# A change to a kernel

A Trainium2 kernel in raw Bass. Each change is traced through the code before it is run; then its result is given, and at the end why.

## The inputs

The reference program's inputs, by name, type and shape:

~~~text
x: float32 [3125, 128]
src: int32 [53125]
dst: int32 [53125]
edge_attr_32: float32 [53125, 32]
L0_gnn_We: float32 [32, 128]
L0_gnn_be: float32 [128]
L0_gnn_Ws: float32 [128, 128]
L0_gnn_bs: float32 [128]
L0_gnn_Wd: float32 [128, 128]
L0_gnn_bd: float32 [128]
L0_gnn_T1: float32 [128, 128]
L0_gnn_tb1: float32 [128]
L0_gnn_T2: float32 [128, 128]
L0_gnn_tb2: float32 [128]
L0_gnn_Wpd: float32 [128, 128]
L0_gnn_bpd: float32 [128]
L0_gnn_Wpe: float32 [128, 128]
L0_gnn_bpe: float32 [128]
L0_gnn_P1: float32 [128, 128]
L0_gnn_pb1: float32 [128]
L0_gnn_P2: float32 [128, 128]
L0_gnn_pb2: float32 [128]
L0_gnn_P3: float32 [128, 128]
L0_gnn_pb3: float32 [128]
~~~

## The kernel

This version passes the check below.

~~~python
from contextlib import ExitStack
import concourse.bass as bass
from concourse import mybir
F32 = mybir.dt.float32
I32 = mybir.dt.int32
ALU = mybir.AluOpType
ACT = mybir.ActivationFunctionType
AX = mybir.AxisListType
P = 128
NODES, EDGES, EDIM = 3125, 53125, 32
TILES = 4
GROUPS = 4
GROUP = TILES * P
STEPS = -(-EDGES // (GROUPS * GROUP))
NG = STEPS * GROUPS
SHIFT = 30
WIN = 96
SLAB = GROUPS * SHIFT
SPAN = SLAB - SHIFT + WIN
LEFT = NG // 2 * SHIFT + WIN // 2 - (NG + 1) * GROUP * NODES // (2 * EDGES)
SLABS = STEPS + 1
SLOPE = 0.2
EPS = 1e-5
CHUNK = 512
PEEL = 3
TCHUNKS = -(-NODES // P)
TBANKS = -(-TCHUNKS // 4)
TROWS = TCHUNKS * P
LAST = SHIFT * (NG - 1)
OUT_ROWS = LAST + WIN
COLS = max(OUT_ROWS, LEFT + TROWS)
END = SLAB - SHIFT
NCH = -(-OUT_ROWS // CHUNK)
assert NODES + LEFT < OUT_ROWS
W_NAMES = ["WsT", "T1", "WdT", "T2T", "Wpe", "Wpd", "P1", "P2", "P3"]
W_FIRST = 2
B_NAMES = ["be", "bs", "bd", "tb2", "bpd", "bpe", "pb1", "pb2"]
def gnn_resnorm(nc, x, xT, srcT, dstT, eT, weights, WeT, bcols, brows, out):
    with ExitStack() as ctx:
        def sb(name, shape, dt=F32):
            return ctx.enter_context(nc.sbuf_tensor(name, shape, dt))
        def psum(name, shape):
            return ctx.enter_context(nc.psum_tensor(name, shape, F32))
        def sem(name):
            return ctx.enter_context(nc.semaphore(name))
        table_src = nc.dram_tensor("table_src", (TROWS, P), F32, kind="Internal").ap()
        table_dst = nc.dram_tensor("table_dst", (TROWS, P), F32, kind="Internal").ap()
        w_sb = sb("w_sb", [P, len(W_NAMES), P])
        wet_sb = sb("wet_sb", [P, EDIM])
        bc_sb = sb("bc_sb", [P, len(B_NAMES)])
        br_sb = sb("br_sb", [1, 2, P])
        xt_sb = sb("xt_sb", [P, COLS])
        tab = sb("tab", [P, TCHUNKS, P])
        dst_i = sb("dst_i", [P, NG * TILES], I32)
        dst_f = sb("dst_f", [P, NG * TILES])
        rel = sb("rel", [P, NG, TILES])
        base_f = sb("base_f", [P, NG])
        bad = sb("bad", [P, NG * TILES])
        badsum = sb("badsum", [P, 1])
        flag = sb("flag", [1, 1], I32)
        iota_f = sb("iota_f", [P, WIN])
        ident = sb("ident", [P, P])
        ones = sb("ones", [P, P])
        bsum = sb("bsum", [P, 2])
        bias = sb("bias", [P, 2, 3])
        w_neg = sb("w_neg", [P, 3, P])
        eps_sb = sb("eps_sb", [P, 1])
        w_src = sb("w_src", [P, P])
        w_dst = sb("w_dst", [P, P])
        w_msg = sb("w_msg", [P, P])
        c_rows = sb("c_rows", [P, P])
        deg_w = sb("deg_w", [P, P])
        idx = sb("idx", [P, 2, 2 * TILES], I32)
        xg = sb("xg", [P, GROUPS, GROUP])
        xgt = sb("xgt", [P, 2, GROUP])
        xspan = sb("xspan", [P, SPAN])
        oh = sb("oh", [P, GROUPS, TILES, WIN])
        ohsum = sb("ohsum", [P, GROUPS, WIN])
        lhs = sb("lhs", [P, GROUPS, GROUP])
        rhs = sb("rhs", [P, GROUPS, P])
        h_pre = sb("h_pre", [P, GROUP])
        h_sb = sb("h_sb", [P, 2, GROUP])
        acc = sb("acc", [P, 2, SPAN])
        slab = sb("slab", [P, 2, 2, SLAB])
        xslab = sb("xslab", [P, 2, SLAB])
        hid = sb("hid", [P, 2, 3, 2, SLAB])
        stats = sb("stats", [SLAB, 2, 6])
        mv = sb("mv", [SLAB, 2, 2])
        sd = sb("sd", [SLAB, 2])
        rstd = sb("rstd", [SLAB, 2])
        y_raw = sb("y_raw", [SLAB, 2, P])
        y_sb = sb("y_sb", [SLAB, 2, P])
        gsrc = sb("gsrc", [P, TILES], I32)
        gdst_i = sb("gdst_i", [P, TILES], I32)
        gdst = sb("gdst", [P, TILES])
        gpre = sb("gpre", [P, 2, P])
        goh = sb("goh", [P, CHUNK])
        giota = sb("giota", [P, CHUNK])
        full = sb("full", [P, 2, NCH * CHUNK])
        ps_t = psum("ps_t", [P, 4, GROUP])
        ps_h = psum("ps_h", [P, 2, GROUP])
        ps_m = psum("ps_m", [P, GROUP])
        ps_l = psum("ps_l", [P, GROUP])
        WINDOWS, TURNED, OHT = 0, 1, 2
        wfirst_in, wrest_in, b_in, dst_in = (sem(k) for k in ("wfirst_in", "wrest_in", "b_in", "dst_in"))
        xt_in = [sem(f"xt_in{k}") for k in range((TBANKS + 1) // 2)]
        iota_done, ident_zero, ident_done = sem("iota_done"), sem("ident_zero"), sem("ident_done")
        ones_done, acc_clear, bias_sum, bias_done = sem("ones_done"), sem("acc_clear"), sem("bias_sum"), sem("bias_done")
        wsrc_mm, wsrc_copied, c_mm, c_copied = sem("wsrc_mm"), sem("wsrc_copied"), sem("c_mm"), sem("c_copied")
        rest_mm, rest_copied, neg_done = sem("rest_mm"), sem("rest_copied"), sem("neg_done")
        ts_mm, ts_copied, ts_stored = sem("ts_mm"), sem("ts_copied"), sem("ts_stored")
        rel_step, bad_done, flag_mm, flag_done = sem("rel_step"), sem("bad_done"), sem("flag_mm"), sem("flag_done")
        idx_in = [sem(f"idx_in{h}") for h in range(2)]
        e_in = [sem(f"e_in{h}") for h in range(2)]
        gathered = [sem(f"gathered{g}") for g in range(GROUPS)]
        x_turned, x_copied = sem("x_turned"), sem("x_copied")
        span_ready, win_mm, win_ready = sem("span_ready"), sem("win_mm"), sem("win_ready")
        oh_ready, oh_turned, oht_ready, ohsum_ready = sem("oh_ready"), sem("oh_turned"), sem("oht_ready"), sem("ohsum_ready")
        pre_done, pre_added, h_ready = sem("pre_done"), sem("pre_added"), sem("h_ready")
        seg_done, acc_added, acc_moved = sem("seg_done"), sem("acc_added"), sem("acc_moved")
        slab_ready, xslab_ready, layer_mm, layer_act, stats_done, var_done, sd_done, rstd_done, y_ready, y_out = (
            [sem(f"{k}{lane}") for lane in range(2)] for k in (
                "slab_ready", "xslab_ready", "layer_mm", "layer_act", "stats_done", "var_done", "sd_done",
                "rstd_done", "y_ready", "y_out"))
        g_td_mm, g_td_copied, g_td_stored = sem("g_td_mm"), sem("g_td_copied"), sem("g_td_stored")
        g_in, g_dst, g_gath, g_pre = sem("g_in"), sem("g_dst"), sem("g_gath"), sem("g_pre")
        g_added, g_h, g_oh, g_mm, g_acc, g_clear, g_iota = (
            sem(k) for k in ("g_added", "g_h", "g_oh", "g_mm", "g_acc", "g_clear", "g_iota"))
        def W(name):
            return w_sb[:, W_NAMES.index(name), :]
        def B(name, n=1):
            k = B_NAMES.index(name)
            return bc_sb[:, k:k + n]
        def wait(eng, s, value):
            if not isinstance(value, int) or value > 0:
                eng.wait_ge(s, value)
        def after(i, g):
            return (i, g + 1) if g + 1 < GROUPS else (i + 1, 0)
        def chunks(b):
            return range(b * 4, min(b * 4 + 4, TCHUNKS))
        def store_bank(eng, table, b):
            c = slice(chunks(b).start, chunks(b).stop)
            return eng.dma_start(table[c.start * P:c.stop * P, :].rearrange("(c p) f -> p c f", p=P), tab[:, c, :])
        def xt_chunk(c):
            return xt_sb[:, LEFT + c * P:LEFT + (c + 1) * P]
        block = ctx.enter_context(nc.Block())
        @block.sync
        def _(sp):
            def load_idx(i, half):
                for g in (2 * half, 2 * half + 1):
                    wait(sp, gathered[g], 16 * TILES * i)
                c = (i * (GROUPS * TILES)) + half * 2 * TILES
                sp.dma_start(idx[:, half, :], srcT[:, bass.ds(c, 2 * TILES)]).then_inc(idx_in[half], 16)
            def load_e(i, half):
                wait(sp, pre_done, (i - 1) * GROUPS + 2 * half + 2)
                sp.dma_start(lhs[WIN:P, 2 * half:2 * half + 2, :],
                             eT[bass.ds(i * GROUPS + 2 * half, 2)].rearrange("n k c -> k n c")).then_inc(e_in[half], 16)
            def step(i):
                for half in range(2):
                    load_idx(i, half)
                    load_e(i, half)
            load_idx(0, 0)
            sp.dma_start(w_sb[:, 0:W_FIRST, :], weights[:, 0:W_FIRST, :]).then_inc(wfirst_in, 16)
            load_idx(0, 1)
            edges_of_xt = [0] + [LEFT + (k + 1) * 8 * P for k in range(len(xt_in) - 1)] + [COLS]
            for k in range(len(xt_in)):
                c = slice(edges_of_xt[k], edges_of_xt[k + 1])
                sp.dma_start(xt_sb[:, c], xT[:, c]).then_inc(xt_in[k], 16)
            load_e(0, 0)
            load_e(0, 1)
            for b in range(TBANKS):
                sp.wait_ge(ts_copied, b + 1)
                store_bank(sp, table_src, b).then_inc(ts_stored, 16)
            for i in range(1, PEEL):
                step(i)
            with sp.Fori(PEEL, STEPS) as i:
                step(i)
            sp.wait_ge(flag_done, 1)
            wrong = sp.value_load(flag[0:1, 0:1], min_val=0, max_val=NG * GROUP)
            with sp.If(wrong > 0):
                for b in range(TBANKS):
                    sp.wait_ge(g_td_copied, b + 1)
                    store_bank(sp, table_dst, b).then_inc(g_td_stored, 16)
                def general_group(n):
                    wait(sp, g_mm, n * (TILES * NCH))
                    sp.dma_start(gsrc[:, :], srcT[:, bass.ds(n * TILES, TILES)]).then_inc(g_in, 16)
                    sp.dma_start(lhs[WIN:P, 0, :], eT[n]).then_inc(g_in, 16)
                general_group(0)
                with sp.Fori(1, NG) as n:
                    general_group(n)
        @block.gpsimd
        def _(pool):
            bound, nothing = pool.alloc_register("bound"), pool.alloc_register("nothing")
            pool.reg_mov(nothing, 0)
            def gather(i, g, table):
                n = i * GROUPS + g
                wait(pool, pre_added, n - GROUPS + 1)
                if g % 2 == 0:
                    pool.wait_ge(idx_in[g // 2], (i + 1) * 16)
                pool.reg_add(bound, nothing, NODES - 1)
                for j in range(TILES):
                    col = (g % 2) * TILES + j
                    pool.indirect_dma_start(
                        out=xg[:, g, j * P:(j + 1) * P], out_offset=None, in_=table[:, :],
                        in_offset=bass.IndirectOffsetOnAxis(ap=idx[:, g // 2, col:col + 1], axis=0),
                        bounds_check=bound, oob_is_err=True).then_inc(gathered[g], 16)
            pool.memset(ident[:, :], 0.0).then_inc(ident_zero, 1)
            pool.iota(iota_f[:, :], [[1, WIN]], base=0, channel_multiplier=0,
                      allow_small_or_imprecise_dtypes=True).then_inc(iota_done, 1)
            pool.iota(base_f[:, :], [[SHIFT, NG]], base=0, channel_multiplier=0,
                      allow_small_or_imprecise_dtypes=True).then_inc(iota_done, 1)
            pool.wait_ge(ident_zero, 1)
            pool.affine_select(out=ident[:, :], in_=ident[:, :], compare_op=ALU.not_equal, fill=1.0,
                               base=0, pattern=[[-1, P]], channel_multiplier=1).then_inc(ident_done, 1)
            for g in range(GROUPS):
                gather(0, g, x)
            pool.wait_ge(ts_stored, 16 * TBANKS)
            for i in range(1, PEEL):
                for g in range(GROUPS):
                    gather(i, g, table_src)
            with pool.Fori(PEEL, STEPS) as i:
                for g in range(GROUPS):
                    gather(i, g, table_src)
            pool.wait_ge(flag_done, 1)
            wrong = pool.value_load(flag[0:1, 0:1], min_val=0, max_val=NG * GROUP)
            with pool.If(wrong > 0):
                pool.iota(giota[:, :], [[1, CHUNK]], base=0, channel_multiplier=0,
                          allow_small_or_imprecise_dtypes=True).then_inc(g_iota, 1)
                pool.wait_ge(g_td_stored, 16 * TBANKS)
                def general_gathers(n):
                    pool.wait_ge(g_in, (n + 1) * 32)
                    pool.wait_ge(g_dst, (n + 1) * 2)
                    wait(pool, g_h, n * TILES)
                    pool.reg_add(bound, nothing, TROWS - 1)
                    for side, table, index in ((0, table_src, gsrc), (1, table_dst, gdst_i)):
                        for j in range(TILES):
                            pool.indirect_dma_start(
                                out=xg[:, side, j * P:(j + 1) * P], out_offset=None, in_=table[:, :],
                                in_offset=bass.IndirectOffsetOnAxis(ap=index[:, j:j + 1], axis=0),
                                bounds_check=bound, oob_is_err=True).then_inc(g_gath, 16)
                general_gathers(0)
                with pool.Fori(1, NG) as n:
                    general_gathers(n)
        @block.tensor
        def _(pe):
            pe.wait_ge(wfirst_in, 16)
            pe.matmul(ps_m[:, 0:P], W("WsT"), W("T1"), start=True, stop=True).then_inc(wsrc_mm, 1)
            pe.wait_ge(wsrc_copied, 1)
            for b in range(TBANKS):
                pe.wait_ge(xt_in[b // 2], 16)
                wait(pe, ts_copied, b - 3)
                for c in chunks(b):
                    mm = pe.matmul(ps_t[:, b % 4, (c % 4) * P:(c % 4 + 1) * P], xt_chunk(c), w_src[:, :],
                                   start=True, stop=True)
                mm.then_inc(ts_mm, 1)
                if b == 0:
                    pe.wait_ge(b_in, 48)
                    pe.wait_ge(bias_sum, 2)
                    pe.wait_ge(ones_done, 1)
                    pe.matmul(ps_h[:, 0, 0:P], bsum[:, 1:2].to_broadcast([P, P]), W("T1"), start=True, stop=False)
                    pe.matmul(ps_h[:, 0, 0:P], ones[0:1, :], br_sb[0:1, 0, :], start=False, stop=True).then_inc(c_mm, 1)
                if b == 4:
                    pe.wait_ge(wrest_in, 16)
                    pe.matmul(ps_h[:, 1, P:2 * P], W("WdT"), W("T1"), start=True, stop=True)
                    pe.matmul(ps_h[:, 1, 2 * P:3 * P], W("T2T"), W("Wpe"), start=True, stop=True)
                    pe.matmul(ps_h[:, 1, 3 * P:4 * P], B("tb2").to_broadcast([P, P]), W("Wpe"), start=True, stop=True)
                    pe.matmul(ps_h[WIN:P, 1, 0:P], wet_sb[:, :], W("T1"), start=True, stop=True).then_inc(rest_mm, 1)
            pe.wait_ge(c_copied, 1)
            pe.wait_ge(rest_copied, 1)
            pe.wait_ge(ident_done, 1)
            pe.wait_ge(ts_copied, TBANKS)
            def windows(i):
                pe.wait_ge(span_ready, i + 1)
                wait(pe, win_ready, i)
                for g in range(GROUPS):
                    mm = pe.matmul(ps_t[0:WIN, WINDOWS, g * P:(g + 1) * P], xspan[:, g * SHIFT:g * SHIFT + WIN],
                                   w_dst[:, :], start=True, stop=True)
                mm.then_inc(win_mm, 1)
            def turn_one_hots(i, g):
                n = i * GROUPS + g
                pe.wait_ge(oh_ready, n + 1)
                wait(pe, oht_ready, n - 1)
                for j in range(TILES):
                    mm = pe.transpose(ps_t[0:WIN, OHT + g % 2, j * P:(j + 1) * P], oh[:, g, j, :], ident[:, :])
                mm.then_inc(oh_turned, 1)
            def turn(g):
                pe.wait_ge(gathered[g], 16 * TILES)
                wait(pe, x_copied, g)
                for j in range(TILES):
                    c = slice(j * P, (j + 1) * P)
                    mm = pe.transpose(ps_t[:, TURNED, c], xg[:, g, c], ident[:, :])
                mm.then_inc(x_turned, 1)
            def pre(i, g):
                n = i * GROUPS + g
                pe.wait_ge(oht_ready, n + 1)
                pe.wait_ge(win_ready, i + 1)
                pe.wait_ge(e_in[g // 2], (i + 1) * 16)
                wait(pe, pre_added, n - 1)
                x_rows = isinstance(i, int) and i == 0
                if x_rows:
                    pe.wait_ge(x_copied, g + 1)
                for j in range(TILES):
                    c = slice(j * P, (j + 1) * P)
                    mm = pe.matmul(ps_h[:, g % 2, c], lhs[:, g, c], rhs[:, g, :], start=True, stop=not x_rows)
                    if x_rows:
                        mm = pe.matmul(ps_h[:, g % 2, c], xgt[:, g % 2, c], w_src[:, :], start=False, stop=True)
                mm.then_inc(pre_done, 1)
            def seg(i, g):
                n = i * GROUPS + g
                pe.wait_ge(oh_ready, n + 1)
                wait(pe, acc_added, n)
                pe.wait_ge(h_ready, n + 1)
                for j in range(TILES):
                    mm = pe.matmul(ps_m[:, 0:WIN], h_sb[:, g % 2, j * P:(j + 1) * P], oh[:, g, j, :],
                                   start=(j == 0), stop=(j == TILES - 1))
                mm.then_inc(seg_done, 1)
            def layer(s, k, width=SLAB, lane=0):
                bank = ps_t[:, WINDOWS, :] if lane else ps_l[:, :]
                o = bank[:, 0:width]
                if k == 0:
                    wait(pe, var_done[lane], s)
                    pe.wait_ge(xslab_ready[lane], s + 1)
                    pe.wait_ge(slab_ready[lane], s + 1)
                    pe.matmul(o, W("Wpd"), xslab[:, lane, 0:width], start=True, stop=False)
                    pe.matmul(o, deg_w[:, :], slab[:, lane, 1, 0:width], start=False, stop=False)
                    pe.matmul(o, w_msg[:, :], slab[:, lane, 0, 0:width], start=False, stop=True).then_inc(layer_mm[lane], 1)
                elif k < 3:
                    pe.wait_ge(layer_act[lane], s * 3 + k)
                    pe.matmul(o, W(f"P{k}"), hid[:, lane, k - 1, 0, 0:width], start=True, stop=False)
                    pe.matmul(o, w_neg[:, k - 1, :], hid[:, lane, k - 1, 1, 0:width],
                              start=False, stop=True).then_inc(layer_mm[lane], 1)
                else:
                    o = bank[0:width, 0:P]
                    pe.wait_ge(layer_act[lane], s * 3 + 3)
                    pe.matmul(o, ones[0:1, 0:width], br_sb[0:1, 1, :], start=True, stop=False)
                    pe.matmul(o, xslab[:, lane, 0:width], ident[:, :], start=False, stop=False)
                    pe.matmul(o, hid[:, lane, 2, 0, 0:width], W("P3"), start=False, stop=False)
                    pe.matmul(o, hid[:, lane, 2, 1, 0:width], w_neg[:, 2, :], start=False, stop=True).then_inc(layer_mm[lane], 1)
            def step(i, k, last=False):
                for g in range(GROUPS):
                    if k == 0:
                        turn(g)
                    else:
                        pre(i, g)
                    if not (last and g == GROUPS - 1):
                        if g == GROUPS - 1:
                            windows(i + 1)
                        turn_one_hots(*after(i, g))
                    if k == 0:
                        pre(i, g)
                    if g >= 2 and k >= 1:
                        layer(i - 1, 2 * (g - 2))
                    if g >= 1:
                        seg(i, g - 1)
                    elif k >= 1:
                        seg(i - 1, GROUPS - 1)
                    if g >= 2 and k >= 1:
                        layer(i - 1, 2 * (g - 2) + 1)
            windows(0)
            turn_one_hots(0, 0)
            step(0, 0)
            pe.wait_ge(neg_done, 1)
            for i in range(1, PEEL):
                step(i, i)
            pe.wait_ge(bad_done, 1)
            pe.matmul(ps_t[0:1, TURNED, 0:1], badsum[:, :], ones[:, 0:1], start=True, stop=True).then_inc(flag_mm, 1)
            with pe.Fori(PEEL, STEPS - 1) as i:
                step(i, PEEL)
            step(STEPS - 1, PEEL, True)
            layer(STEPS - 1, 0, END)
            layer(STEPS - 1, 1, END)
            seg(STEPS - 1, GROUPS - 1)
            layer(STEPS - 1, 2, END)
            layer(0, 0, WIN, 1)
            layer(STEPS - 1, 3, END)
            for k in range(1, 4):
                layer(0, k, WIN, 1)
            pe.wait_ge(flag_done, 1)
            wrong = pe.value_load(flag[0:1, 0:1], min_val=0, max_val=NG * GROUP)
            with pe.If(wrong > 0):
                for b in range(TBANKS):
                    wait(pe, g_td_copied, b - 1)
                    for c in chunks(b):
                        mm = pe.matmul(ps_t[:, b % 2, (c % 4) * P:(c % 4 + 1) * P], xt_chunk(c), w_dst[:, :],
                                       start=True, stop=True)
                    mm.then_inc(g_td_mm, 1)
                pe.wait_ge(g_td_copied, TBANKS)
                def general_group(n):
                    pe.wait_ge(g_in, (n + 1) * 32)
                    for j in range(TILES):
                        m = n * TILES + j
                        wait(pe, g_h, m)
                        pe.matmul(ps_h[:, 0, 0:P], lhs[WIN:P, 0, j * P:(j + 1) * P], rhs[WIN:P, 0, :],
                                  start=True, stop=True).then_inc(g_pre, 1)
                        pe.wait_ge(g_h, m + 1)
                        for c in range(NCH):
                            q = m * NCH + c
                            wait(pe, g_acc, q)
                            pe.wait_ge(g_oh, q + 1)
                            pe.matmul(ps_t[:, 0, :], h_sb[:, 0, 0:P], goh[:, :], start=True, stop=True).then_inc(g_mm, 1)
                general_group(0)
                with pe.Fori(1, NG) as n:
                    general_group(n)
                with pe.Fori(0, STEPS) as s:
                    for k in range(4):
                        layer(s + STEPS, k)
                for k in range(4):
                    layer(2 * STEPS, k, WIN)
        @block.scalar
        def _(act):
            act.dma_start(dst_i[:, :], dstT).then_inc(dst_in, 16)
            act.dma_start(bc_sb[:, :], bcols).then_inc(b_in, 16)
            act.dma_start(br_sb[:, :, :], brows).then_inc(b_in, 16)
            act.dma_start(wet_sb[:, :], WeT).then_inc(b_in, 16)
            act.dma_start(w_sb[:, W_FIRST:, :], weights[:, W_FIRST:, :]).then_inc(wrest_in, 16)
            def copy_span(i):
                wait(act, win_mm, i)
                act.activation(xspan[:, :], xt_sb[:, bass.ds(i * SLAB, SPAN)], ACT.Copy).then_inc(span_ready, 1)
            def copy_windows(i):
                act.wait_ge(win_mm, i + 1)
                wait(act, pre_done, i * GROUPS)
                act.activation(rhs[0:WIN, :, :].rearrange("w g f -> w (g f)"), ps_t[0:WIN, WINDOWS, :],
                               ACT.Copy).then_inc(win_ready, 1)
            def copy_one_hots(i, g):
                n = i * GROUPS + g
                act.wait_ge(oh_turned, n + 1)
                wait(act, pre_done, n - GROUPS + 1)
                act.activation(lhs[0:WIN, g, :], ps_t[0:WIN, OHT + g % 2, :], ACT.Copy).then_inc(oht_ready, 1)
            def copy_turned(g):
                act.wait_ge(x_turned, g + 1)
                wait(act, pre_done, g - 1)
                act.activation(xgt[:, g % 2, :], ps_t[:, TURNED, :], ACT.Copy).then_inc(x_copied, 1)
            def copy_xslab(s, col, width=SLAB, lane=0):
                wait(act, layer_mm[lane], s * 4)
                act.activation(xslab[:, lane, 0:width], xt_sb[:, bass.ds(col, width)], ACT.Copy).then_inc(xslab_ready[lane], 1)
            def layer_out(s, k, width=SLAB, lane=0):
                act.wait_ge(layer_mm[lane], s * 4 + (k + 1))
                o = ps_t[:, WINDOWS, 0:width] if lane else ps_l[:, 0:width]
                act.activation(hid[:, lane, k, 0, 0:width], o, ACT.Relu, bias=bias[:, 0, k:k + 1])
                act.activation(hid[:, lane, k, 1, 0:width], o, ACT.Relu, bias=bias[:, 1, k:k + 1],
                               scale=-1.0).then_inc(layer_act[lane], 1)
            def deviation(s, width=SLAB, lane=0):
                act.wait_ge(var_done[lane], s + 1)
                act.activation(sd[0:width, lane:lane + 1], mv[0:width, lane, 1:2], ACT.Sqrt,
                               bias=eps_sb[0:width, :]).then_inc(sd_done[lane], 1)
            def store(s, row, width=SLAB, lane=0):
                act.wait_ge(y_ready[lane], s + 1)
                act.dma_start(out[bass.ds(row, width), :], y_sb[0:width, lane, :]).then_inc(y_out[lane], 16)
            def step(i, k, last=False):
                for g in range(GROUPS):
                    if k == 0:
                        copy_turned(g)
                    if not (last and g == GROUPS - 1):
                        if g == GROUPS - 1:
                            copy_windows(i + 1)
                        copy_one_hots(*after(i, g))
                    if g == 2 and not last:
                        copy_span(i + 1)
                    if g == 0 and k >= 2:
                        deviation(i - 2)
                    if g == 1 and k >= 2:
                        store(i - 2, (i - 2) * SLAB)
                    if g == 1 and k >= 1:
                        copy_xslab(i - 1, (i - 1) * SLAB)
                    if g == 2 and k >= 1:
                        layer_out(i - 1, 0)
                        layer_out(i - 1, 1)
                    if g == 3 and k >= 1:
                        layer_out(i - 1, 2)
            act.wait_ge(rest_mm, 1)
            act.activation(w_dst[:, :], ps_h[:, 1, P:2 * P], ACT.Copy)
            act.activation(w_msg[:, :], ps_h[:, 1, 2 * P:3 * P], ACT.Copy)
            act.activation(deg_w[:, :], ps_h[:, 1, 3 * P:4 * P], ACT.Copy)
            act.activation(rhs[WIN:P, :, :], ps_h[WIN:P, 1, None, 0:P].to_broadcast([EDIM, GROUPS, P]),
                           ACT.Copy).then_inc(rest_copied, 1)
            act.wait_ge(xt_in[0], 16)
            copy_span(0)
            copy_windows(0)
            copy_one_hots(0, 0)
            step(0, 0)
            for s in xt_in[1:]:
                act.wait_ge(s, 16)
            act.wait_ge(bias_done, 3)
            for i in range(1, PEEL):
                step(i, i)
            with act.Fori(PEEL, STEPS - 1) as i:
                step(i, PEEL)
            step(STEPS - 1, PEEL, True)
            copy_xslab(STEPS - 1, (STEPS - 1) * SLAB, END)
            copy_xslab(0, LAST, WIN, 1)
            deviation(STEPS - 2)
            layer_out(STEPS - 1, 0, END)
            store(STEPS - 2, (STEPS - 2) * SLAB)
            layer_out(STEPS - 1, 1, END)
            layer_out(STEPS - 1, 2, END)
            layer_out(0, 0, WIN, 1)
            layer_out(0, 1, WIN, 1)
            deviation(STEPS - 1, END)
            layer_out(0, 2, WIN, 1)
            store(STEPS - 1, (STEPS - 1) * SLAB, END)
            deviation(0, WIN, 1)
            store(0, LAST, WIN, 1)
            act.wait_ge(y_out[0], 16 * STEPS)
            act.wait_ge(y_out[1], 16)
            act.wait_ge(flag_done, 1)
            wrong = act.value_load(flag[0:1, 0:1], min_val=0, max_val=NG * GROUP)
            with act.If(wrong > 0):
                def general_slab(s, col, width=SLAB):
                    copy_xslab(s, col, width)
                    for k in range(3):
                        layer_out(s, k, width)
                    deviation(s, width)
                    store(s, col, width)
                with act.Fori(0, STEPS) as s:
                    general_slab(s + STEPS, s * SLAB)
                general_slab(2 * STEPS, LAST, WIN)
                act.wait_ge(y_out[0], 16 * (STEPS + SLABS))
        @block.vector
        def _(dve):
            dve.memset(ones[:, :], 1.0).then_inc(ones_done, 1)
            dve.memset(eps_sb[:, :], EPS)
            dve.memset(acc[:, :, :], 0.0).then_inc(acc_clear, 1)
            dve.wait_ge(iota_done, 2)
            dve.wait_ge(dst_in, 16)
            dve.tensor_scalar(dst_f[:, :], dst_i[:, :], float(LEFT), None, ALU.add).then_inc(rel_step, 1)
            dve.wait_ge(rel_step, 1)
            dve.tensor_tensor(rel[:, :, :], dst_f[:, :].rearrange("p (n j) -> p n j", j=TILES),
                              base_f[:, :, None].to_broadcast([P, NG, TILES]), ALU.subtract).then_inc(rel_step, 1)
            dve.wait_ge(wsrc_mm, 1)
            dve.tensor_copy(w_src[:, :], ps_m[:, 0:P]).then_inc(wsrc_copied, 1)
            dve.wait_ge(b_in, 48)
            dve.tensor_tensor(bsum[:, 0:1], B("be"), B("bs"), ALU.add).then_inc(bias_sum, 1)
            dve.wait_ge(bias_sum, 1)
            dve.tensor_tensor(bsum[:, 1:2], bsum[:, 0:1], B("bd"), ALU.add).then_inc(bias_sum, 1)
            dve.wait_ge(c_mm, 1)
            dve.tensor_copy(c_rows[:, :], ps_h[:, 0, 0:P]).then_inc(c_copied, 1)
            dve.wait_ge(c_copied, 1)
            for b in range(TBANKS):
                n = len(chunks(b))
                dve.wait_ge(ts_mm, b + 1)
                dve.tensor_tensor(tab[:, b * 4:b * 4 + n, :], ps_t[:, b % 4, 0:n * P].rearrange("p (c f) -> p c f", c=n),
                                  c_rows[:, None, :].to_broadcast([P, n, P]), ALU.add).then_inc(ts_copied, 1)
            def layer_constants():
                dve.tensor_tensor(bias[:, 0, 0:1], B("bpd"), B("bpe"), ALU.add).then_inc(bias_done, 1)
                dve.tensor_copy(bias[:, 0, 1:3], B("pb1", 2)).then_inc(bias_done, 1)
                dve.wait_ge(wrest_in, 16)
                dve.tensor_scalar(w_neg[:, :, :], w_sb[:, W_NAMES.index("P1"):, :], -SLOPE, None, ALU.mult).then_inc(neg_done, 1)
                dve.wait_ge(bias_done, 2)
                dve.tensor_scalar(bias[:, 1, :], bias[:, 0, :], -1.0, None, ALU.mult).then_inc(bias_done, 1)
            def count_bad():
                relv = rel[:, :, :].rearrange("p n j -> p (n j)")
                dve.tensor_scalar(bad[:, :], relv, 0.0, None, ALU.is_lt).then_inc(rel_step, 1)
                dve.wait_ge(rel_step, 3)
                dve.scalar_tensor_tensor(out=bad[:, :], in0=relv, scalar=float(WIN - 1), in1=bad[:, :],
                                         op0=ALU.is_gt, op1=ALU.add).then_inc(rel_step, 1)
                dve.wait_ge(rel_step, 4)
                dve.tensor_reduce(badsum[:, :], bad[:, :], AX.X, ALU.add).then_inc(bad_done, 1)
            def one_hots(i, g):
                n = i * GROUPS + g
                wait(dve, seg_done, n - GROUPS + 1)
                dve.tensor_tensor(
                    oh[:, g, :, :], iota_f[:, None, 0:WIN].to_broadcast([P, TILES, WIN]),
                    rel[:, bass.ds(n, 1), :].rearrange("p a j -> p (a j)")[:, :, None].to_broadcast([P, TILES, WIN]),
                    ALU.is_equal).then_inc(oh_ready, 1)
                dve.wait_ge(oh_ready, n + 1)
                dve.tensor_reduce(ohsum[:, g, :], oh[:, g, :, :].rearrange("p j w -> p w j"), AX.X,
                                  ALU.add).then_inc(ohsum_ready, 1)
            def hidden(i, g):
                n = i * GROUPS + g
                dve.wait_ge(pre_done, n + 1)
                dve.wait_ge(gathered[g], (i + 1) * (16 * TILES))
                wait(dve, h_ready, n)
                if isinstance(i, int) and i == 0:
                    dve.tensor_tensor(h_pre[:, :].rearrange("p (j f) -> p j f", j=TILES),
                                      ps_h[:, g % 2, :].rearrange("p (j f) -> p j f", j=TILES),
                                      c_rows[:, None, :].to_broadcast([P, TILES, P]), ALU.add).then_inc(pre_added, 1)
                else:
                    dve.tensor_tensor(h_pre[:, :], ps_h[:, g % 2, :], xg[:, g, :], ALU.add).then_inc(pre_added, 1)
                dve.wait_ge(pre_added, n + 1)
                wait(dve, seg_done, n - 1)
                dve.scalar_tensor_tensor(out=h_sb[:, g % 2, :], in0=h_pre[:, :], scalar=SLOPE, in1=h_pre[:, :],
                                         op0=ALU.mult, op1=ALU.max).then_inc(h_ready, 1)
            def add_sums(i, g, moves):
                n = i * GROUPS + g
                wait(dve, acc_moved, moves * 2)
                wait(dve, acc_added, n)
                dve.wait_ge(ohsum_ready, n + 1)
                o = g * SHIFT
                dve.tensor_tensor(acc[:, 1, o:o + WIN], acc[:, 1, o:o + WIN], ohsum[:, g, :], ALU.add)
                dve.wait_ge(seg_done, n + 1)
                dve.tensor_tensor(acc[:, 0, o:o + WIN], acc[:, 0, o:o + WIN], ps_m[:, 0:WIN], ALU.add).then_inc(acc_added, 1)
            def close_slab(s):
                dve.wait_ge(acc_added, (s + 1) * GROUPS)
                wait(dve, layer_mm[0], s * 4)
                dve.tensor_copy(slab[:, 0, :, :], acc[:, :, 0:SLAB]).then_inc(slab_ready[0], 1)
                dve.wait_ge(slab_ready[0], s + 1)
                dve.tensor_copy(acc[:, :, 0:SPAN - SLAB], acc[:, :, SLAB:SPAN]).then_inc(acc_moved, 1)
                dve.wait_ge(acc_moved, s * 2 + 1)
                dve.memset(acc[:, :, SPAN - SLAB:SPAN], 0.0).then_inc(acc_moved, 1)
            def hand_on(s, groups, col, width, lane=0):
                dve.wait_ge(acc_added, groups)
                wait(dve, layer_mm[lane], s * 4)
                dve.tensor_copy(slab[:, lane, :, 0:width], acc[:, :, col:col + width]).then_inc(slab_ready[lane], 1)
            def statistics(s, width=SLAB, lane=0):
                y = ps_t[0:width, WINDOWS, 0:P] if lane else ps_l[0:width, 0:P]
                dve.wait_ge(layer_mm[lane], s * 4 + 4)
                dve.bn_stats(stats[0:width, lane, :], y).then_inc(stats_done[lane], 1)
                dve.wait_ge(stats_done[lane], s + 1)
                dve.tensor_copy(y_raw[0:width, lane, :], y)
                dve.bn_aggr(mv[0:width, lane, :], stats[0:width, lane, :]).then_inc(var_done[lane], 1)
            def normalize(s, width=SLAB, lane=0):
                dve.wait_ge(sd_done[lane], s + 1)
                dve.reciprocal(rstd[0:width, lane:lane + 1], sd[0:width, lane:lane + 1]).then_inc(rstd_done[lane], 1)
                wait(dve, y_out[lane], s * 16)
                dve.wait_ge(rstd_done[lane], s + 1)
                dve.tensor_scalar(y_sb[0:width, lane, :], y_raw[0:width, lane, :], mv[0:width, lane, 0:1],
                                  rstd[0:width, lane:lane + 1], ALU.subtract, ALU.mult).then_inc(y_ready[lane], 1)
            def step(i, k, last=False):
                for g in range(GROUPS):
                    if not (last and g == GROUPS - 1):
                        one_hots(*after(i, g))
                    if g == 1 and k >= 2:
                        normalize(i - 2)
                    if g >= 1:
                        hidden(i, g - 1)
                    elif k >= 1:
                        hidden(i - 1, GROUPS - 1)
                    if g == 0 and k >= 2:
                        statistics(i - 2)
                    if g >= 2:
                        add_sums(i, g - 2, i)
                    elif k >= 1:
                        add_sums(i - 1, g + GROUPS - 2, i - 1)
                    if g == 1 and k >= 1:
                        close_slab(i - 1)
            dve.wait_ge(rel_step, 2)
            dve.wait_ge(acc_clear, 1)
            one_hots(0, 0)
            step(0, 0)
            layer_constants()
            count_bad()
            for i in range(1, PEEL):
                step(i, i)
            with dve.Fori(PEEL, STEPS - 1) as i:
                step(i, PEEL)
            step(STEPS - 1, PEEL, True)
            add_sums(STEPS - 1, GROUPS - 2, STEPS - 1)
            hand_on(STEPS - 1, NG - 1, 0, END)
            statistics(STEPS - 2)
            hidden(STEPS - 1, GROUPS - 1)
            normalize(STEPS - 2)
            add_sums(STEPS - 1, GROUPS - 1, STEPS - 1)
            hand_on(0, NG, END, WIN, 1)
            statistics(STEPS - 1, END)
            normalize(STEPS - 1, END)
            dve.wait_ge(flag_mm, 1)
            dve.tensor_copy(flag[:, :], ps_t[0:1, TURNED, 0:1]).then_inc(flag_done, 1)
            statistics(0, WIN, 1)
            normalize(0, WIN, 1)
            dve.wait_ge(flag_done, 1)
            wrong = dve.value_load(flag[0:1, 0:1], min_val=0, max_val=NG * GROUP)
            with dve.If(wrong > 0):
                for b in range(TBANKS):
                    n = len(chunks(b))
                    dve.wait_ge(g_td_mm, b + 1)
                    dve.tensor_copy(tab[:, b * 4:b * 4 + n, :].rearrange("p c f -> p (c f)"),
                                    ps_t[:, b % 2, 0:n * P]).then_inc(g_td_copied, 1)
                dve.memset(full[:, :, :], 0.0).then_inc(g_clear, 1)
                dve.wait_ge(g_clear, 1)
                dve.wait_ge(g_iota, 1)
                def general_group(n):
                    wait(dve, g_mm, n * (TILES * NCH))
                    dve.tensor_copy(gdst[:, :], dst_f[:, bass.ds(n * TILES, TILES)]).then_inc(g_dst, 1)
                    dve.tensor_copy(gdst_i[:, :], dst_i[:, bass.ds(n * TILES, TILES)]).then_inc(g_dst, 1)
                    dve.wait_ge(g_dst, (n + 1) * 2)
                    dve.wait_ge(g_gath, (n + 1) * (32 * TILES))
                    for j in range(TILES):
                        m = n * TILES + j
                        c = slice(j * P, (j + 1) * P)
                        dve.wait_ge(g_pre, m + 1)
                        dve.tensor_tensor(gpre[:, 0, :], ps_h[:, 0, 0:P], xg[:, 0, c], ALU.add).then_inc(g_added, 1)
                        dve.wait_ge(g_added, m * 2 + 1)
                        dve.tensor_tensor(gpre[:, 1, :], gpre[:, 0, :], xg[:, 1, c], ALU.add).then_inc(g_added, 1)
                        wait(dve, g_mm, m * NCH)
                        dve.wait_ge(g_added, m * 2 + 2)
                        dve.scalar_tensor_tensor(out=h_sb[:, 0, 0:P], in0=gpre[:, 1, :], scalar=SLOPE, in1=gpre[:, 1, :],
                                                 op0=ALU.mult, op1=ALU.max).then_inc(g_h, 1)
                        for k in range(NCH):
                            q = m * NCH + k
                            wait(dve, g_mm, q)
                            wait(dve, g_acc, q)
                            dve.tensor_scalar(goh[:, :], giota[:, :], float(CHUNK * k), gdst[:, j:j + 1],
                                              ALU.add, ALU.is_equal).then_inc(g_oh, 1)
                            dve.wait_ge(g_oh, q + 1)
                            part = slice(k * CHUNK, (k + 1) * CHUNK)
                            dve.tensor_tensor(full[:, 1, part], full[:, 1, part], goh[:, :], ALU.add)
                            dve.wait_ge(g_mm, q + 1)
                            dve.tensor_tensor(full[:, 0, part], full[:, 0, part], ps_t[:, 0, :], ALU.add).then_inc(g_acc, 1)
                general_group(0)
                with dve.Fori(1, NG) as n:
                    general_group(n)
                dve.wait_ge(g_acc, NG * TILES * NCH)
                def general_slab(s, col, width=SLAB):
                    dve.wait_ge(layer_mm[0], s * 4)
                    dve.tensor_copy(slab[:, 0, :, 0:width], full[:, :, bass.ds(col, width)]).then_inc(slab_ready[0], 1)
                    statistics(s, width)
                    normalize(s, width)
                with dve.Fori(0, STEPS) as s:
                    general_slab(s + STEPS, s * SLAB)
                general_slab(2 * STEPS, LAST, WIN)
def kernel(**inputs):
    import numpy as np
    import concourse.bacc as bacc
    from concourse.bass_utils import run_bass_kernel_spmd as run
    a = {k.replace("L0_gnn_", ""): np.ascontiguousarray(v) for k, v in inputs.items()}
    padded = NG * GROUP
    def edges(v, fill):
        full = np.full((padded,) + v.shape[1:], fill, v.dtype)
        full[:EDGES] = v
        return full.reshape((NG, P, TILES) + v.shape[1:])
    xT = np.zeros((P, COLS), a["x"].dtype)
    xT[:, LEFT:LEFT + NODES] = a["x"].T
    a["WsT"], a["WdT"], a["T2T"] = a["Ws"].T, a["Wd"].T, a["T2"].T
    arrays = {
        "x": a["x"],
        "xT": xT,
        "srcT": edges(a["src"], 0).transpose(1, 0, 2).reshape(P, -1),
        "dstT": edges(a["dst"], NODES).transpose(1, 0, 2).reshape(P, -1),
        "eT": edges(a["edge_attr_32"], 0).transpose(0, 3, 2, 1).reshape(NG, EDIM, GROUP),
        "weights": np.stack([a[k] for k in W_NAMES], axis=1),
        "WeT": a["We"].T,
        "bcols": np.stack([a[k] for k in B_NAMES], axis=1),
        "brows": np.stack([a["tb1"], a["pb3"]])[None],
    }
    nc = bacc.Bacc("TRN2", target_bir_lowering=False, num_devices=1)
    feed, args = {}, []
    for name, v in arrays.items():
        feed[f"in_{name}"] = np.ascontiguousarray(v)
        args.append(nc.dram_tensor(f"in_{name}", v.shape, mybir.dt.from_np(v.dtype), kind="ExternalInput").ap())
    args.append(nc.dram_tensor("out_rows", (OUT_ROWS, P), F32, kind="ExternalOutput").ap())
    gnn_resnorm(nc, *args)
    r = run(nc, [feed], core_ids=[0])
    return r.results[0]["out_rows"][LEFT:LEFT + NODES]
~~~

## The check

Each version is built for the chip and then run in the instruction-level simulator with its race detector on. The run must end, and the outputs must be finite and agree with the reference within bounds. A version can fail by a data race, a semaphore race, a deadlock, NaN or inf, wrong values, a read of memory that it has not written, or a refusal by the build. The simulator fills memory that was never written with NaN and refuses most reads of bytes that still belong to an earlier tile. The race detector takes semaphore waits and drains, with what follows from them, as order. Queue order serves between TensorE's matmuls and transposes, except in the row-tile case below; on another engine it does not order a compute instruction's write after an earlier compute instruction's read, whatever the distance. It also counts as data races, when nothing orders them, two engines on one PSUM bank and 32-partition quadrant, reads included; two matmuls from different row tiles of one tiling mode into one bank and quadrant; and two Pool instructions in which different Q7 cores both read or both write the same 16 partitions, the cores being counted from each operand's start partition. A wait on an engine's compute instruction covers its earlier compute instructions. Most reads of SBUF or PSUM bytes last written under another tensor's name are refused, padding included.

## Change 1, to the kernel above

~~~diff
--- before.py
+++ after.py
@@ -378,6 +378,7 @@
             pe.wait_ge(flag_done, 1)
             wrong = pe.value_load(flag[0:1, 0:1], min_val=0, max_val=NG * GROUP)
             with pe.If(wrong > 0):
+                pe.wait_ge(var_done[1], 1)
                 for b in range(TBANKS):
                     wait(pe, g_td_copied, b - 1)
                     for c in chunks(b):
@@ -549,7 +550,7 @@
                 dve.tensor_scalar(bias[:, 1, :], bias[:, 0, :], -1.0, None, ALU.mult).then_inc(bias_done, 1)
             def count_bad():
                 relv = rel[:, :, :].rearrange("p n j -> p (n j)")
-                dve.tensor_scalar(bad[:, :], relv, 0.0, None, ALU.is_lt).then_inc(rel_step, 1)
+                dve.tensor_scalar(bad[:, :], relv, 1000.0, None, ALU.is_lt).then_inc(rel_step, 1)
                 dve.wait_ge(rel_step, 3)
                 dve.scalar_tensor_tensor(out=bad[:, :], in0=relv, scalar=float(WIN - 1), in1=bad[:, :],
                                          op0=ALU.is_gt, op1=ALU.add).then_inc(rel_step, 1)
~~~

### Trace

1. Hunk one: inside PE's `If(wrong > 0)`, a new `pe.wait_ge(var_done[1], 1)` stands before the matmuls into `ps_t[:, b % 2, ...]`. Hunk two: the first comparison of `count_bad` becomes `rel < 1000.0`. It touches `bad`, `badsum`, `flag` and all `If` branches.

2. Sizes: STEPS = 26, NG = 104, LEFT = 1608 - 1581 = 27, LAST = 3090, OUT_ROWS = 3186, COLS = 3227, NCH = 7, TCHUNKS = 25, TBANKS = 7. With the windowed path correct, every `rel` is in 0..95; padding gives 3125 + 27 - 3090 = 62. Each entry counts 1 and none counts 2. Each partition sums 416 and the flag is 53248. Does that exceed `max_val=NG * GROUP`? It equals it, and is exact in fp32. All five engines take the general branch.

3. Can the new wait hang? `statistics(0, WIN, 1)` increments `var_done[1]` on DVE before DVE's `If`; its inputs, `layer(0, 3, WIN, 1)`, precede PE's `If`. It is met.

4. What does it protect? Bank 0 of `ps_t` is read by `bn_stats` and `tensor_copy(y_raw...)`, both ahead of the incrementing `bn_aggr`, so the wait covers them. ACT's lane 1 reads are covered by `layer_act[1]` at 3. Bank 1 was read by the flag copy, closed by `flag_done`. Bank b reuse waits `g_td_copied >= b - 1`, exactly the copy of b - 2.

5. DVE overwrites `tab`, last read by the `table_src` stores. Is that ordered? Pool waited `ts_stored >= 112` before gathers of i >= 1, and DVE waited on those `gathered` counts. Closed. Pool waits `g_td_stored >= 112`, the full total of seven stores, before reading `table_dst`.

6. Group 0: SP writes `gsrc` and `lhs[WIN:P, 0, :]` after `flag_done`; DVE had then waited `pre_done` at 104, so PE's reads of `lhs` are over. `g_in` reaches 32 only with both DMAs. Pool needs `g_dst >= 2`; its overwritten `xg` slots 0 and 1 were read by `hidden` before `flag_done`. Eight gathers give 128 = 32 * TILES. Indices reach 3125, below 3200, and the zero column of `xt_sb` makes that row finite.

7. Middle group n = 50: SP waits `g_mm >= 1400`. The last of those matmuls follows `g_h` 200, which follows all gathers and every `g_pre`, so `gsrc` and `lhs` are free. DVE's same wait implies the `goh` reads of `gdst` finished through `g_oh`. `gdst_i` is free because `g_gath` was waited. Pool waits `g_h >= 200` before touching `xg`. Last group n = 103: `g_mm` ends at 2912, `g_gath` at 13312.

8. Inner loop: PE writes `ps_h[:, 0, 0:P]` after `g_h >= m`, hence after DVE's read, and that also frees `gpre`. `h_sb` waits `g_mm >= 7m`. `goh` waits `g_mm >= q` and `g_acc >= q`; the latter covers the earlier `full[:, 1]` read of `goh`. PE writes bank 0 after `g_acc >= q`. The row tile at 96 writes only `ps_h`, read by DVE before the next write. Bank conflict question closed.

9. Values: the edge term plus `table_src` with `c_rows` plus `table_dst` gives the preactivation. `gdst` includes LEFT; padding lands at column 3152, outside the returned rows 27..3151. Counts per edge partition are contracted by `deg_w`, as in the windows.

10. Slabs: main lane 0 leaves `slab_ready`, `xslab_ready` and `var_done` at 26, `layer_mm` at 104. General s = 26 starts with those values. DVE waits 104, ACT waits 104, PE needs 27 readies. Is `y_raw` or `mv` rewritten over an earlier DVE read? PE's layer needs `xslab_ready`, issued by ACT after `store(s - 1)` waited `y_ready`; closed. `y_sb` waits `y_out[0] >= 16s`.

11. Output rows: the main stores were awaited on both lanes. General rows 3000..3119 and 3090..3185 overlap, but the last `normalize` waits `y_out[0] >= 832`, before its store. The final wait is 16 * 53 = 848, matching 26 + 27 stores. Slab 25 reads columns to 3119, inside `xt_sb` and `full`.

12. The riskiest new access is the general PE write into `ps_t` bank 0 after lane 1 statistics; `pe.wait_ge(var_done[1], 1)` closes it. The general branch otherwise balances in counts and order. The remaining doubt is the flag at its stated maximum. The forecast is a pass.

Verdict before the run: it passes the check (chance of passing: 86 in 100).

### Result

The version passed the check.

## Why change 1 passed

A near version failed with a data race:

~~~text
PsumBankConflict: PSUM bank conflict (core 0): DVE READ(ps_t) and the earlier PE WRITE(ps_t) both use PSUM bank 0, partitions 0-31, and nothing orders them: the earlier instruction is PE instruction #1718 and engine DVE is only synchronized with PE instructions through #1714.
Prior Instruction I-1080 :  PE Matmult out=[dt.float32@ps_t_set+384:[[2048, 128], [1, 128]]] in=[dt.float32@w_dst_set:[[128, 128], [1, 128]], dt.float32@xt_sb_set+411:[[3227, 128], [1, 128]]] start_tensor_calc=True stop_tensor_calc=True tile_size=(128, 128) tile_position=(0, 0)  update:S[g_td_mm]++1
[cut]
~~~

From that version to this one:

~~~diff
--- before.py
+++ after.py
@@ -379,4 +379,5 @@
             wrong = pe.value_load(flag[0:1, 0:1], min_val=0, max_val=NG * GROUP)
             with pe.If(wrong > 0):
+                pe.wait_ge(var_done[1], 1)
                 for b in range(TBANKS):
                     wait(pe, g_td_copied, b - 1)
~~~

The forced count makes `wrong` 53248, so every engine enters `If(wrong > 0)`. The weakest place is `ps_t` bank 0. DVE increments `flag_done` before it runs `statistics(0, WIN, 1)`, and that call reads `ps_t[0:width, WINDOWS, 0:P]`. PE's `pe.wait_ge(flag_done, 1)` therefore says nothing about those reads, while its first general matmuls (b = 0) write the same bank.

The near version lacks only `pe.wait_ge(var_done[1], 1)`. Its message names the PE write at `ps_t_set+384` from `xt_sb_set+411`. Since 411 = 27 + 3 * 128, that is the fourth chunk of b = 0. DVE was synchronized only through #1714, four instructions before #1718, which likely is the last lane 1 layer matmul. The DVE instruction is cut; likely it is `bn_stats` or the copy to `y_raw`.

With the line, PE waits for `bn_aggr`, which DVE issues after both reads, and the check's rule is that a wait on an engine's compute instruction covers its earlier compute instructions. The rule that two engines may not use one bank and quadrant unordered comes from the message and the check, and the Trainium skill's PSUM page states it too. The kernel before the change has the same unguarded branch; there `wrong` is 0 on the test's inputs, so the branch is not entered.

On a chip. No chip run of this version is shown, and a pass in the simulator leaves that open.

The trace in hindsight. The forecast was right. Step 4 decided it: it names both DVE reads of bank 0 and the `bn_aggr` increment behind them, and step 12 picks the same access as the riskiest. Recounted values agree: LEFT 27, flag 53248, `g_mm` 2912, `g_gath` 13312, `y_out[0]` 832 and 848. The pass settles, for the simulator, the doubt about a flag equal to `max_val`, and that the forced branch ends with matching values.

To carry over. When a change makes a rarely taken branch run, check that the flag admitting an engine to it was raised after the other engines' last reads of each PSUM bank the branch writes; here `flag_done` came before the lane 1 statistics, so a wait on `var_done[1]` was needed.
